# A change to a kernel

A Trainium2 kernel in raw Bass. Each change is traced through the code before it is run; then its result is given, and at the end why.

## The inputs

From the reference program:

~~~python
kernel_name = 'mk_gnn_preln_d2_gnn_r8_7b52c6'
~~~

The reference program's inputs, by name, type and shape:

~~~text
x: float32 [6250, 128]
src: int32 [100000]
dst: int32 [100000]
edge_attr_128: float32 [100000, 128]
L0_gnn_W1_nbr: float32 [128, 128]
L0_gnn_W1_root: float32 [128, 128]
L0_gnn_b1: float32 [128]
L0_gnn_W2_nbr: float32 [128, 128]
L0_gnn_W2_root: float32 [128, 128]
L0_gnn_b2: float32 [128]
L1_gnn_W: float32 [256, 384]
L1_gnn_b: float32 [256]
L1_gnn_gamma: float32 [256]
L1_gnn_beta: float32 [256]
~~~

## The kernel

This version passes the check below. Parts that the changes do not touch are left out, as marked.

~~~python
import concourse.bass as bass
from concourse import mybir
from contextlib import ExitStack
def build_gnn(nc, x, src_cols, dst_cols, src_rows, dst_rows, edge_t, w1n, w1r, w2n, w2r, b1, b2,
              wab, wc, lb, gamma_beta, out, edges):
    F32, BF16, I32, I16 = mybir.dt.float32, mybir.dt.bfloat16, mybir.dt.int32, mybir.dt.int16
    ALU = mybir.AluOpType
    ACT = mybir.ActivationFunctionType
    AX = mybir.AxisListType
    ds = bass.ds
    P = 128
    NP, F = x.shape
    NT = NP // P
    NB = 7
    NI = NT // NB
    GT = 4
    GE = GT * P
    NG = edge_t.shape[0]
    TILES = NG * GT
    E = edges
    SL = 4
    ITER = NG // SL
    ACC_OF = [n % 5 for n in range(SL * GT - 1)] + [5]
    ACCS = max(ACC_OF) + 1
    H2 = 2 * F
    F3 = 3 * F
    EPS = 1e-5
    SUBS = [(0, 3), (3, 5), (5, 7)]
    CH = len(SUBS) * NI
    assert NI * NB == NT and ITER * SL == NG and NG % 4 == 0 and NT == ITER
    HALF = NG // 2
    ctx = ExitStack()
    with ctx:
        def sb(name, shape, dt=F32):
            return ctx.enter_context(nc.sbuf_tensor(name, shape, dt))
        def dram(name, shape, dt=F32):
            return nc.dram_tensor(name, shape, dt).ap()
        def sem(name):
            return ctx.enter_context(nc.semaphore(name))
        h_tab = [dram("h0_tab", (NP, F3), BF16), dram("h1_tab", (NP, F3), BF16)]
        p_tab = dram("p_tab", (NP, H2))
        z_tab = dram("z_tab", (NG, P, 2 * GE))
        acc_tab = [dram(f"acc{k}_tab", (NP + P, F)) for k in range(ACCS)]
# ... lines 44 to 46 left out
        X = sb("X", [P, NT, F])
        H = sb("H", [P, NT, F])
        Q = sb("Q", [P, 3, NT, H2], BF16)
# ... lines 50 to 55 left out
        WAB = sb("WAB", [P, 2 * H2])
        WC = sb("WC", [P, H2])
        B1, B2 = sb("B1", [P, F]), sb("B2", [P, F])
        LB = sb("LB", [P, 2])
        GB = sb("GB", [P, 4])
# ... lines 61 to 68 left out
        cnt = sb("cnt", [P, TILES])
        inv_deg = sb("inv_deg", [P, NT])
        ones = sb("ones", [P, P])
        ones_bf = sb("ones_bf", [P, P], BF16)
        bn = sb("bn", [P, 24])
        ARENA = 11776
        arena = sb("arena", [P, ARENA])
        q_space = Q[:].rearrange("p a b c -> p (a b c)").bitcast(F32)
        def carve(space, at, *shape, dt=F32):
            n = 1
            for d in shape:
                n *= d
            w = n if dt in (F32, I32) else n // 2
            assert at + w <= space.shape[1], (at, w)
            v = space[:, at:at + w]
            if dt != F32:
                v = v.bitcast(dt)
            if len(shape) == 2:
                v = v.rearrange("p (a b) -> p a b", a=shape[0])
            elif len(shape) == 3:
                v = v.rearrange("p (a b c) -> p a b c", a=shape[0], b=shape[1])
            return v, at + w
        AGG, _ = carve(arena, 0, NT, F + 1)
# ... lines 92 to 107 left out
        zero, a = carve(q_space, a, F)
        stat, a = carve(q_space, a, 6, NT)
        o_s, a = carve(q_space, a, 2, NB * F)
        rest, a = carve(q_space, a, 3, NB * F)
        parts, _ = carve(q_space, a, 5, NB * F3, dt=BF16)
        a = a + 3 * NB * F3 // 2
        rows, a = carve(q_space, a, SL * GT, F3, dt=BF16)
        onehot, a = carve(q_space, a, 2, GE, dt=BF16)
        s16, a = carve(q_space, a, 2, GE, dt=I16)
        junk, a = carve(q_space, a, 2, P)
        hs, a = carve(q_space, a, F)
# ... lines 119 to 127 left out
        PS = ctx.enter_context(nc.psum_tensor("PS", [P, 8, 512], F32))
        def pair_sums(bank, cols):
            return PS[:, ds(bank, 1), cols].rearrange("p a f -> p (a f)")
        def banks(n):
            return PS[:, n:n + 2, :].rearrange("p a b -> p (a b)")[:, 0:NB * F]
        def bc(ap, n):
            return ap.unsqueeze(2).to_broadcast([ap.shape[0], ap.shape[1], n])
        def rep(ap, n):
            return ap.unsqueeze(1).to_broadcast([ap.shape[0], n, ap.shape[1]])
        class Sems:
            pass
        def ring(name, n):
            return [sem(f"{name}{k}") for k in range(n)]
        def split_sems(k, name):
            k.source = sem(f"{name}_source")
            k.part, k.rest = ring(f"{name}_part", 3), ring(f"{name}_rest", 2)
            k.stored = ring(f"{name}_stored", 5)
        def norm_sems(k, name):
            k.centred, k.squared = sem(f"{name}_centred"), sem(f"{name}_squared")
            k.squares_used = sem(f"{name}_squares_used")
            k.var, k.root = sem(f"{name}_var"), sem(f"{name}_root")
# ... lines 149 to 154 left out
        floats_ready = sem("floats_ready")
        chain = sem("dve_chain")
        ln = Sems()
        split_sems(ln, "ln")
        norm_sems(ln, "ln")
        agg_zeroed = sem("agg_zeroed")
        rows_landed = ring("rows_landed", SL)
        conv, node = [], []
        for c in range(2):
# ... lines 164 to 169 left out
            n = Sems()
            n.product = sem(f"node{c}_product")
            if c == 0:
                split_sems(n, "node0")
            else:
                norm_sems(n, "node1")
                n.x_ready, n.h_ready, n.stored = sem("node1_x_ready"), sem("node1_h_ready"), sem("node1_stored")
# ... lines 177 to 183 left out
        pq.part, pq.rest = ring("pq_part", 3), ring("pq_rest", 2)
# ... lines 185 to 190 left out
        norm.ready = sem("norm_ready")
# ... lines 192 to 202 left out
        def stepper(eng, s, base=0):
            n = [0]
            def step(ins):
                n[0] += 1
                ins.then_inc(s, 1)
                eng.wait_ge(s, base + n[0])
            step.n = n
            return step
        def windows(eng, g):
            word = nc.values_load(words[0:1, ds(g, 1)], engines=(eng.engine,), min_val=0,
                                  max_val=64 * (NT - 1) + NT - 1,
                                  skip_runtime_bounds_check_because="dst lies in the padded nodes")
            return eng.snap(word // 64), eng.snap(word % 64 + 1)
        def window(w):
            return nc.s_assert_within(w, 0, NT - 1,
                                      skip_runtime_bounds_check_because="dst lies in the padded nodes")
        def tick(eng, reg):
            eng.reg_add(reg, reg, 1)
            return eng.snap(reg, min_val=1, max_val=NG * NT)
        def in_turn(eng, lag, body):
            for s in range(SL):
                body(0, s)
            with eng.Fori(1, ITER) as i:
                for s in range(SL):
                    body(i, s)
            for s in range(lag):
                body(ITER, s)
        def back(i, s, n):
            i, s = (i, s - n) if s >= n else (i - 1, s - n + SL)
            if isinstance(i, int) and not 0 <= i < ITER:
                return None
            return i, s
        def rows_of(tab, i):
            return tab[ds(i * (NB * P), NB * P), :].rearrange("(j p) f -> p j f", p=P)
        def runs_of(tab, i):
            return tab[i * (NB * P):(i + 1) * (NB * P), :].rearrange("(p j) f -> p (j f)", j=NB)
        def row16(tab, g):
            return tab[ds(g, 1), :].to_broadcast([P, GE])
        def square(tab, g):
            return tab[ds(g, 1)].rearrange("a p e -> (a p) e")
        def node_tiles(t, i):
            return t[:, i * NB:(i + 1) * NB, :].rearrange("p a b -> p (a b)")
        def as_tiles(ap):
            return ap.rearrange("p (a b) -> p a b", b=F)
        def part(i, j):
            return parts[:, i % 5, :].rearrange("p (a b) -> p a b", b=F3)[:, :, j * F:(j + 1) * F]
        def pq_tiles(c):
            j0, j1 = SUBS[c % len(SUBS)]
            return c // len(SUBS) * NB + j0, j1 - j0
        def pq_bank(c, half):
            b = 2 + 3 * (c % 2)
            return PS[:, b:b + pq_tiles(c)[1], half * H2:(half + 1) * H2]
        def q_part(c, j):
            t, n = pq_tiles(c)
            return Q[:, j, t:t + n, :]
        def q_rest(c):
            return qr[:, c % 2, 0:pq_tiles(c)[1] * H2].rearrange("p (a b) -> p a b", b=H2)
        def all_stored(eng, ring):
            for q in range(len(ring)):
                eng.wait_ge(ring[q], 16 * len(range(q, NI, len(ring))))
        block = ctx.enter_context(nc.Block())
        @block.sync
        def _(sp):
            for i in range(NI):
                sp.dma_start(X[:, i * NB:(i + 1) * NB, :], rows_of(x, i)).then_inc(in_x[i], 16)
            sp.dma_start(dr_i[0:HALF], dst_rows.rearrange("(p c) e -> p c e", c=2)).then_inc(in_idx, 16)
            sp.dma_start(sr_i[0:HALF], src_rows.rearrange("(p c) e -> p c e", c=2)).then_inc(in_idx, 16)
# ... lines 270 to 275 left out
            def zero_rows(i):
                for k in range(2, ACCS):
                    sp.dma_start(acc_tab[k][ds(i * P, P), :], zero).then_inc(acc_zeroed, 16)
            def store_parts(k, tab):
                for i in range(NI):
                    sp.wait_ge(k.part[2], i + 1)
                    sp.dma_start(rows_of(tab, i), parts[:, i % 5, :].rearrange("p (j f) -> p j f", f=F3)
                                 ).then_inc(k.stored[i % 5], 16)
            def load_src(c):
                with sp.Fori(0, ITER) as i:
                    for j in range(2):
                        sp.wait_ge(conv[c].counted, i * (2 * GT) + (j + 1) * GT)
                        sp.dma_start(s16[:, j, :], row16(src16_tab, i * SL + 2 * j + c)
                                     ).then_inc(conv[c].s16_landed[j], 16)
                    if c == 0:
                        zero_rows(i)
            store_parts(ln, h_tab[0])
            sp.wait_ge(natural_ready, 3)
            sp.dma_start(dst16_tab.rearrange("(p c) e -> p c e", c=2), dr16[0:HALF]).then_inc(natural_stored, 16)
            sp.dma_start(src16_tab.rearrange("(p c) e -> p c e", c=2), sr16[0:HALF]).then_inc(natural_stored, 16)
# ... lines 296 to 299 left out
            for k in range(ACCS):
                sp.dma_start(acc_tab[k][NP:NP + P, :], zero).then_inc(acc_zeroed, 16)
            load_src(0)
            store_parts(node[0], h_tab[1])
            load_src(1)
            for i in range(NI):
                sp.wait_ge(node[1].x_ready, i + 1)
                sp.dma_start(rows_of(acc_tab[0], i), X[:, i * NB:(i + 1) * NB, :]).then_inc(node[1].stored, 16)
            for i in range(NI + 1):
                if i < NI:
                    sp.wait_ge(node[1].h_ready, i + 1)
                    sp.dma_start(rows_of(acc_tab[1], i), H[:, i * NB:(i + 1) * NB, :]).then_inc(node[1].stored, 16)
                if i >= 1:
                    sp.wait_ge(pq.p_ready, len(SUBS) * i)
                    sp.dma_start(rows_of(p_tab, i - 1), p_s[:, (i - 1) % 2, :].rearrange("p (j f) -> p j f", f=H2)
                                 ).then_inc(pq.p_stored[(i - 1) % 2], 16)
            def load_edges(g, s):
                sp.dma_start(ebuf[:, s, :], square(edge_t, g)).then_inc(p1.edges_landed[s], 16)
                sp.dma_start(d16[:, s, :], row16(dst16_tab, g)).then_inc(p1.edges_landed[s], 16)
            all_stored(sp, pq.p_stored)
            sp.wait_ge(pq.part[2], CH)
            for s in range(SL):
                load_edges(s, s)
            def edges_in_z_out(i, s):
                g = i * SL + s
                if not (isinstance(i, int) and i == ITER - 1):
                    sp.wait_ge(p1.done, g + SL + 1)
                    load_edges(g + SL, s)
                sp.wait_ge(p1.z_ready, g + SL + 1)
                sp.dma_start(square(z_tab, g), zb[:, s, :]).then_inc(p1.z_stored[s], 16)
# ... lines 330 to 344 left out
            def store_out(i):
                q = i % 3
                sp.wait_ge(fin_step, (ACCS - 1) * (i + 1))
                sp.dma_start(runs_of(out, i), fin[:, q, 0:NB * F]).then_inc(fin_out[q], 16)
# ... lines 349 to 361 left out
        def _(pool):
            nc.gpsimd.iota(iota_i[:], pattern=[[1, F]], base=0, channel_multiplier=0).then_inc(iota_done, 1)
            nc.gpsimd.iota(win_i[:, 0, :], pattern=[[-P, NT]], base=0, channel_multiplier=0).then_inc(iota_done, 1)
            nc.gpsimd.iota(win_i[:, 1, :], pattern=[[P, NT]], base=0, channel_multiplier=1).then_inc(iota_done, 1)
            nc.gpsimd.memset(zero, 0.0).then_inc(zero_ready, 1)
            nc.gpsimd.memset(ones[:], 1.0)
            nc.gpsimd.memset(ones_bf[:], 1.0)
            nc.gpsimd.memset(AGG, 0.0).then_inc(agg_zeroed, 1)
            def gather_all(n, table, buf, width, freed, before):
                for g in range(NG):
                    s = g % SL
                    if g >= SL:
                        pool.wait_ge(freed, before + g - SL + 1)
                        pool.sem_inc(wait_done, 1)
                    for k in range(GT):
                        t = g * GT + k
                        nc.gpsimd.indirect_dma_start(buf[:, s * GT + k, 0:width], None, table,
                                                     bass.IndirectOffsetOnAxis(src_i[:, t:t + 1], 0)
                                                     ).then_inc(rows_landed[s], 16)
            pool.wait_ge(in_idx, 64)
            all_stored(pool, ln.stored)
            gather_all(0, h_tab[0], rows, F3, conv[0].group_done, 0)
            pool.wait_ge(node[0].part[0], NI)
            nc.gpsimd.memset(AGG, 0.0).then_inc(agg_zeroed, 1)
            all_stored(pool, node[0].stored)
            gather_all(1, h_tab[1], rows, F3, conv[1].group_done, 0)
            all_stored(pool, pq.p_stored)
            gather_all(2, p_tab, prow, H2, p1.done, SL)
            def scatter(i, s):
                g = i * SL + s
                pool.wait_ge(p2.drow_ready, g + 3)
                if s == 1 and i >= 1:
                    pool.wait_ge(p2.scattered[ACCS - 1], i * 16)
                for k in range(GT):
                    n = s * GT + k
                    acc = ACC_OF[n]
                    before = ACC_OF[:n].count(acc)
                    if i >= 1 or before:
                        pool.wait_ge(p2.scattered[acc], (i * ACC_OF.count(acc) + before) * 16)
                    pool.sem_inc(p2.drow_free if k == GT - 1 else wait_done, 1)
                    nc.gpsimd.indirect_dma_start(acc_tab[acc],
                                                 bass.IndirectOffsetOnAxis(scat_i[:, g * GT + k:g * GT + k + 1], 0),
                                                 drow[:, s, k * F:(k + 1) * F], None,
                                                 compute_op=ALU.add).then_inc(p2.scattered[acc], 16)
            pool.wait_ge(node[1].stored, 16 * 2 * NI)
            pool.sem_inc(p2.drow_free, SL - 2)
            for i in range(ITER):
# ... lines 409 to 411 left out
        def _(act):
            def squares(k):
                for i in range(NI):
                    act.wait_ge(k.centred, i + 1)
                    if i >= 2:
                        act.wait_ge(k.squares_used, i - 1)
                    nc.scalar.activation(o_s[:, i % 2, :], node_tiles(H, i), ACT.Square).then_inc(k.squared, 1)
                act.wait_ge(k.var, 1)
                nc.scalar.activation(stat[:, 3, :], stat[:, 2, :], ACT.Sqrt).then_inc(k.root, 1)
            def split(k, relu_of=None):
                for i in range(NI + 2):
                    if i < NI:
                        act.wait_ge(k.source, i + 1)
                        if i >= 5:
                            act.wait_ge(k.stored[i % 5], 16 * (i // 5))
                        out = part(i, 0)
                        if relu_of is None:
                            nc.scalar.copy(out, as_tiles(node_tiles(H, i))).then_inc(k.part[0], 1)
                        else:
                            nc.scalar.activation(node_tiles(H, i), relu_of[:, i % 2, :], ACT.Relu)
                            nc.scalar.activation(out, as_tiles(relu_of[:, i % 2, :]), ACT.Relu).then_inc(k.part[0], 1)
                    for j in (1, 2):
                        if 0 <= i - j < NI:
                            act.wait_ge(k.rest[j - 1], i - j + 1)
                            nc.scalar.copy(part(i - j, j), as_tiles(rest[:, (i - j) % 3, :])).then_inc(k.part[j], 1)
            squares(ln)
            split(ln)
            for c in range(2):
                k, n = conv[c], node[c]
                if c == 0:
                    act.wait_ge(in_idx, 64)
                    nc.scalar.copy(dr16[0:HALF], dr_i[0:HALF]).then_inc(natural_ready, 1)
                    nc.scalar.copy(sr16[0:HALF], sr_i[0:HALF]).then_inc(natural_ready, 1)
                    nc.scalar.copy(src_f[:], src_i[:])
                    nc.scalar.copy(dst_f[:], dst_i).then_inc(floats_ready, 1)
                with act.Fori(0, ITER) as i:
                    act.wait_ge(n.root_turned, i + 1)
# ... lines 449 to 451 left out
                    act.wait_ge(n.root_turned, i + 2)
                    nc.scalar.copy(hst, PS[:, 2, 0:F]).then_inc(n.root_lhs, 1)
                    act.wait_ge(n.root_product, i + 1)
                    act.sem_inc(wait_done, 1)
                    nc.scalar.copy((H if c == 0 else X)[:, ds(i, 1), :].rearrange("p a f -> p (a f)"),
                                   PS[:, 3, 0:F]).then_inc(n.root_done, 1)
                if c == 0:
                    split(n, relu_of=o_s)
                else:
                    squares(n)
            def turned_h(i):
                act.wait_ge(pq.turned, i + 1)
                if i >= 2:
                    act.wait_ge(pq.product, len(SUBS) * (i - 1))
                nc.scalar.copy(ht[:, i % 2, :], banks(0)).then_inc(pq.evicted, 1)
            def second_part(c):
                act.wait_ge(pq.rest[0], c + 1)
                nc.scalar.copy(q_part(c, 1), q_rest(c)).then_inc(pq.part[1], 1)
            turned_h(0)
            for c in range(CH):
# ... lines 472 to 475 left out
                nc.scalar.copy(p_s[:, i % 2, j0 * H2:j1 * H2].rearrange("p (j f) -> p j f", f=H2), pq_bank(c, 0)
                               ).then_inc(pq.p_ready, 1)
                nc.scalar.copy(q_part(c, 0), pq_bank(c, 1)).then_inc(pq.part[0], 1)
                if j0 == 0 and i + 1 < NI:
                    turned_h(i + 1)
# ... lines 481 to 483 left out
            def evict(i, s):
                g = i * SL + s
                act.wait_ge(p1.done, g + SL + 1)
                if not (isinstance(i, int) and i == 0):
                    act.wait_ge(p1.z_stored[s], i * 16)
                    act.wait_ge(p1.stats_done, g - SL + 1)
                for h in range(2):
                    ins = nc.scalar.activation(zb[:, s, h * GE:(h + 1) * GE], PS[:, 2 * s + h, :], ACT.Identity,
                                               bias=LB[:, h:h + 1])
                ins.then_inc(p1.z_ready, 1)
# ... lines 494 to 499 left out
            def softened(i, s):
                g = i * SL + s
                act.wait_ge(p2.abs_ready, g + 1)
                nc.scalar.activation(soft[:, s, :], soft[:, s, :], ACT.Exp, scale=-1.0).then_inc(p2.act_step, 1)
                act.wait_ge(p2.act_step, g + 1)
                nc.scalar.activation(soft[:, s, :], soft[:, s, :], ACT.Ln, bias=1.0).then_inc(p2.ln_ready, 1)
            def gate(i, s):
                g = i * SL + s
                act.wait_ge(p2.soft_ready, g + SL + 1)
                nc.scalar.activation(soft[:, s, 0:GE], soft[:, s, 0:GE], ACT.Exp, scale=-1.0
                                     ).then_inc(p2.gate_ready, 1)
            def take_msg(i, s):
                g, q = i * SL + s, s % 2
                act.wait_ge(p2.turned, g + 3)
                act.wait_ge(p2.merged, g + 1)
                nc.scalar.copy(msg[:, q, :], PS[:, 2 + q, :]).then_inc(p2.msg_ready, 1)
            def take_sums(i, s):
                g = i * SL + s
                act.wait_ge(p2.merged, g + 3)
                act.wait_ge(p2.drow_free, g + 1)
                nc.scalar.copy(drow[:, s, :], PS[:, 4 + s % 2, :]).then_inc(p2.drow_ready, 1)
            def pass2(i, s):
                for n, stage in ((0, softened), (1, gate), (3, take_msg), (4, take_sums)):
                    at = back(i, s, n)
                    if at:
                        stage(*at)
            nc.scalar.preload_act_table_set("natural_log_exp_and_others")
            act.wait_ge(norm.ready, 1)
            act.sem_inc(p2.msg_ready, 2)
            act.sem_inc(p2.drow_ready, 2)
            in_turn(act, 4, pass2)
        @block.vector
        def _(dve):
# ... lines 533 to 537 left out
            step(v.tensor_copy(wpos[:], win_i[:, 1, :]))
            step(v.tensor_scalar(ident[:], iota[:], wpos[:, 0:1], None, ALU.is_equal))
            v.tensor_scalar(lower[:], iota[:], wpos[:, 0:1], None, ALU.is_lt).then_inc(consts, 1)
            def split(k, combine=None):
                for i in range(NI + 2):
                    if combine and i < NI:
                        combine(i)
                    for j in (0, 1):
                        n = i - j - (1 if combine else 0)
                        if not 0 <= n < NI:
                            continue
                        dve.wait_ge(k.part[j], n + 1)
                        if j == 0 and n >= 3:
                            dve.wait_ge(k.part[2], n - 2)
                        if j == 1:
                            dve.wait_ge(k.rest[0], n + 1)
                        v.tensor_tensor(as_tiles(rest[:, n % 3, :]),
                                        as_tiles(rest[:, n % 3, :] if j else node_tiles(H, n)), part(n, j),
                                        ALU.subtract).then_inc(k.rest[j], 1)
            def inverse_root(step, var, root, inv, tmp):
                step(v.reciprocal(inv, root))
                step(v.tensor_tensor(tmp, inv, inv, ALU.mult))
                step(v.tensor_tensor(tmp, tmp, var, ALU.mult))
                step(v.tensor_scalar(tmp, tmp, -0.5, 1.5, ALU.mult, ALU.add))
                step(v.tensor_tensor(inv, inv, tmp, ALU.mult))
            def row_sum(i):
                return v.tensor_reduce(stat[:, 0, i * NB:(i + 1) * NB], X[:, i * NB:(i + 1) * NB, :], AX.X, ALU.add)
            def layer_norm(k, out_ready):
                step(v.tensor_scalar(stat[:, 1, :], stat[:, 0, :], -1.0 / F, None, ALU.mult))
                for i in range(NI + 1):
                    if i < NI:
                        t = slice(i * NB, (i + 1) * NB)
                        v.tensor_tensor(H[:, t, :], X[:, t, :], bc(stat[:, 1, t], F), ALU.add).then_inc(k.centred, 1)
                    if i >= 1:
                        dve.wait_ge(k.squared, i)
                        v.tensor_reduce(stat[:, 0, (i - 1) * NB:i * NB], as_tiles(o_s[:, (i - 1) % 2, :]), AX.X, ALU.add
                                        ).then_inc(k.squares_used, 1)
                dve.wait_ge(k.squares_used, NI)
                v.tensor_scalar(stat[:, 2, :], stat[:, 0, :], 1.0 / F, EPS, ALU.mult, ALU.add).then_inc(k.var, 1)
                dve.wait_ge(k.root, 1)
                inverse_root(step, stat[:, 2, :], stat[:, 3, :], stat[:, 4, :], stat[:, 5, :])
                for i in range(NI):
                    t = slice(i * NB, (i + 1) * NB)
                    v.scalar_tensor_tensor(H[:, t, :], H[:, t, :], 0.0, bc(stat[:, 4, t], F), ALU.max, ALU.mult
                                           ).then_inc(out_ready, 1)
                    yield i
            for i in range(NI):
                dve.wait_ge(in_x[i], 16)
                step(row_sum(i))
            for i in layer_norm(ln, ln.source):
                pass
            split(ln)
            dve.wait_ge(in_idx, 64)
            d = dr_i[0:HALF]
            step(v.tensor_reduce(gmn_i[0:HALF], d, AX.X, ALU.min))
# ... lines 593 to 597 left out
            def add_sums(k, n, w):
                dve.wait_ge(k.sum_ready, n)
                dve.wait_ge(k.sum_added, n)
                cols = slice(0, F + 1) if k is conv[0] else slice(0, F)
                a = AGG[:, ds(w, 1), cols].rearrange("p a b -> p (a b)")
                v.tensor_tensor(a, a, pair_sums((n + 1) % 2, cols), ALU.add).then_inc(k.sum_added, 1)
            def sum_by_window(k, g, pair, before):
                lo, hi = windows(dve, g)
                with dve.Fori(lo, hi) as w:
                    n, w = tick(dve, pair), window(w)
                    v.scalar_tensor_tensor(onehot[:, ds(n % 2, 1), :].rearrange("p a (t b) -> p (a t) b", b=P),
                                           bc(dst_f[:, ds(g * GT, GT)], P), wneg[:, ds(w, 1)],
                                           rep(iota[:], GT), ALU.add, ALU.is_equal).then_inc(k.onehot_ready, 1)
                    add_sums(k, n, dve.snap(before, min_val=0, max_val=NT - 1))
                    dve.reg_mov(before, w)
            def count_repeats(k, g, j, i):
                dve.wait_ge(k.s16_landed[j], i * 16 + 16)
                for t in range(GT):
                    dve.wait_ge(k.counted, i * (2 * GT) + j * GT + t + 2 * GT - 1)
                    v.scalar_tensor_tensor(junk[:, t % 2, :], s16[:, j, t * P:(t + 1) * P],
                                           src_f[:, ds(g * GT + t, 1)], lower[:], ALU.is_equal, ALU.mult,
                                           accum_out=cnt[:, ds(g * GT + t, 1)]).then_inc(k.counted, 1)
# ... lines 620 to 622 left out
            for c in range(2):
# ... lines 624 to 628 left out
                dve.reg_mov(before, 0)
                v.memset(PS[:, 0, 0:F + 1], 0.0).then_inc(k.sum_ready, 1)
                dve.sem_inc(k.counted, 2 * GT)
                with dve.Fori(0, ITER) as i:
# ... lines 633 to 651 left out
                def combine(i):
                    t = slice(i * NB, (i + 1) * NB)
                    dve.wait_ge(n.product, i + 1)
                    if c == 0 and i >= 2:
                        dve.wait_ge(n.part[0], i - 1)
                    o = as_tiles(o_s[:, i % 2, :])
                    step(v.tensor_tensor(o, as_tiles(banks(4 + i % 2 * 2)), bc(inv_deg[:, t], F), ALU.mult))
                    if c == 0:
                        v.tensor_tensor(o, o, H[:, t, :], ALU.add).then_inc(n.source, 1)
                    else:
                        v.tensor_tensor(X[:, t, :], o, X[:, t, :], ALU.add).then_inc(n.x_ready, 1)
                        dve.wait_ge(n.x_ready, i + 1)
                        step(row_sum(i))
                if c == 0:
                    split(n, combine)
            for i in range(NI):
                combine(i)
            def rests(c):
                if c < CH:
                    dve.wait_ge(pq.part[0], c + 1)
                    if c >= 2:
                        dve.wait_ge(pq.part[2], c - 1)
                    v.tensor_tensor(q_rest(c), pq_bank(c, 1), q_part(c, 0), ALU.subtract).then_inc(pq.rest[0], 1)
                if c >= 1:
                    dve.wait_ge(pq.part[1], c)
                    dve.wait_ge(pq.rest[0], c)
                    v.tensor_tensor(q_rest(c - 1), q_rest(c - 1), q_part(c - 1, 1), ALU.subtract
                                    ).then_inc(pq.rest[1], 1)
                    dve.wait_ge(pq.rest[1], c)
                    v.tensor_copy(q_part(c - 1, 2), q_rest(c - 1)).then_inc(pq.part[2], 1)
            for i in layer_norm(node[1], node[1].h_ready):
                if i >= 2:
# ... lines 684 to 687 left out
            def onehot_by_window(i, s, pair):
                lo, hi = windows(dve, i * SL + s)
                dve.wait_ge(p1.edges_landed[s], i * 32 + 32)
                with dve.Fori(lo, hi) as w:
                    m, w = tick(dve, pair), window(w)
                    dve.wait_ge(p1.oht_used, m)
                    v.tensor_scalar(oht[:, ds(m % 2, 1), :].rearrange("p a e -> p (a e)"), d16[:, s, :],
                                    wpos[:, ds(w, 1)], None, ALU.is_equal).then_inc(p1.oht_ready, 1)
            def count_z(g, s, valid=GE):
                dve.wait_ge(p1.z_ready, g + SL + 1)
                for h in range(2):
                    ins = v.bn_stats(stats[:, h, ds(g, 1), :].rearrange("p a b -> p (a b)"),
                                     zb[:, s, h * GE:h * GE + valid])
                ins.then_inc(p1.stats_done, 1)
# ... lines 702 to 705 left out
            def pass1(i, s):
                if back(i, s, 0):
                    onehot_by_window(i, s, pair)
                at = back(i, s, 1)
                if at:
                    g = at[0] * SL + at[1]
                    count_z(g, at[1], E - g * GE if isinstance(g, int) and g == NG - 1 else GE)
# ... lines 713 to 726 left out
            def take_z(i, s):
                g = i * SL + s
                dve.wait_ge(p2.z_in[s], i * 32 + 32)
                v.tensor_scalar(zin[:, s, 0:GE], zin[:, s, 0:GE], bn[:, 12:13], bn[:, 13:14], ALU.mult, ALU.add
                                ).then_inc(p2.dve_step, 1)
                v.tensor_scalar(zin[:, s, GE:2 * GE], zin[:, s, GE:2 * GE], bn[:, 9:10], bn[:, 11:12],
                                ALU.mult, ALU.add).then_inc(p2.dve_step, 1)
                dve.wait_ge(p2.dve_step, g * 2 + 2)
                v.tensor_scalar(soft[:, s, :].bitcast(I32), zin[:, s, :].bitcast(I32), 0x7FFFFFFF, None,
                                ALU.bitwise_and).then_inc(p2.abs_ready, 1)
            def soften(i, s):
                g = i * SL + s
                dve.wait_ge(p2.ln_ready, g + 1)
                v.scalar_tensor_tensor(soft[:, s, :], zin[:, s, :], 0.0, soft[:, s, :], ALU.max, ALU.add
                                       ).then_inc(p2.soft_ready, 1)
            def message(i, s):
                g, q = i * SL + s, s % 2
                dve.wait_ge(p2.merged, g + 1)
                v.tensor_tensor(same[:, q, :].rearrange("p (a b) -> p a b", b=P),
                                s16b[:, s, :].rearrange("p (a b) -> p a b", b=P),
                                bc(src_f[:, ds(g * GT, GT)], P), ALU.is_equal).then_inc(p2.same_ready, 1)
                dve.wait_ge(p2.gate_ready, g + 1)
                dve.wait_ge(p2.turned, g + 1)
                v.tensor_tensor(msg_t[:, q, :], soft[:, s, 0:GE], soft[:, s, GE:2 * GE], ALU.mult
                                ).then_inc(p2.msg_t_ready, 1)
            def pass2(i, s):
                for n, stage in ((0, take_z), (1, soften), (2, message)):
                    at = back(i, s, n)
                    if at:
                        stage(*at)
# ... lines 757 to 769 left out
        def _(pe):
# ... lines 771 to 775 left out
            def place(b, j):
                return PS[:, b + j // 4, (j % 4) * F:(j % 4 + 1) * F]
            for c in range(2):
# ... lines 779 to 783 left out
                with pe.Fori(0, ITER) as i:
                    for s in range(SL):
                        lo, hi = windows(pe, i * SL + s)
                        pe.wait_ge(rows_landed[s], i * (16 * GT) + 16 * GT * (c * ITER + 1))
                        with pe.Fori(lo, hi):
                            m = tick(pe, pair)
                            pe.wait_ge(k.onehot_ready, m)
                            pe.wait_ge(k.sum_added, m)
                            hot = onehot[:, ds(m % 2, 1), :].rearrange("p a e -> p (a e)")
                            for t in range(GT):
                                for j in (2, 1, 0):
                                    ins = mm(pair_sums(m % 2, slice(0, F)), rows[:, s * GT + t, j * F:(j + 1) * F],
                                             hot[:, t * P:(t + 1) * P],
                                             start=t == 0 and j == 2, stop=t == GT - 1 and j == 0,
                                             skip_group_check=True)
                            for t in range(GT if c == 0 else 0):
                                ins = mm(pair_sums(m % 2, slice(F, F + 1)), hot[:, t * P:(t + 1) * P], ones_bf[:, 0:1],
                                         start=t == 0, stop=t == GT - 1, skip_group_check=True)
                            ins.then_inc(k.sum_ready, 1)
                        mm(PS[:, 7, 0:1], ones_bf[:], ones_bf[:, 0:1], start=True, stop=True).then_inc(k.group_done, 1)
                        if s == 0:
                            pe.wait_ge(n.root_staged, i + 1)
                            turn(PS[:, 2, 0:F], hs, ident[:]).then_inc(n.root_turned, 1)
                        elif s == 2:
                            pe.wait_ge(n.root_lhs, i + 1)
                            mm(PS[:, 3, 0:F], hst, wr[:], start=True, stop=False)
                            ins = mm(PS[:, 3, 0:F], ones[0:1, :], b[0:1, :], start=False, stop=c == 0)
                            if c == 1:
                                ins = mm(PS[:, 3, 0:F], ident[:], X[:, ds(i, 1), :].rearrange("p a f -> p (a f)"),
                                         start=False, stop=True)
                            ins.then_inc(n.root_product, 1)
                tick(pe, pair)
                pe.wait_ge(k.sum_added, tick(pe, pair))
                for i in range(NI):
                    if i >= 2:
                        pe.wait_ge(node[0].source if c == 0 else node[1].x_ready, i - 1)
                    for j in range(NB):
                        ins = mm(place(4 + i % 2 * 2, j), AGG[:, i * NB + j, 0:F], wn[:], start=True, stop=True)
                    ins.then_inc(n.product, 1)
            def turn_h(i):
                pe.wait_ge(node[1].h_ready, i + 1)
                if i >= 1:
                    pe.wait_ge(pq.evicted, i)
                for j in range(NB):
                    ins = turn(place(0, j), H[:, i * NB + j, :], ident[:])
                ins.then_inc(pq.turned, 1)
            turn_h(0)
            for c in range(CH):
# ... lines 832 to 872 left out
            def turn_msg(i, s):
                g, q = i * SL + s, s % 2
                pe.wait_ge(p2.msg_t_ready, g + 3)
                pe.wait_ge(p2.msg_ready, g + 1)
                for t in range(GT):
                    ins = turn(PS[:, 2 + q, t * P:(t + 1) * P], msg_t[:, q, t * P:(t + 1) * P], ident[:])
                ins.then_inc(p2.turned, 1)
            def merge(i, s):
                g, q = i * SL + s, s % 2
                pe.wait_ge(p2.msg_ready, g + 3)
                pe.wait_ge(p2.same_ready, g + SL + 1)
                pe.wait_ge(p2.drow_ready, g + 1)
                for t in range(GT):
                    c = slice(t * P, (t + 1) * P)
                    ins = mm(PS[:, 4 + q, c], same[:, q, c], msg[:, q, c], start=True, stop=True)
                ins.then_inc(p2.merged, 1)
            def pass2(i, s):
                for n, stage in ((0, turn_msg), (1, merge)):
                    at = back(i, s, n)
                    if at:
                        stage(*at)
# ... lines 894 to 897 left out
def kernel(x, src, dst, edge_attr_128, L0_gnn_W1_nbr, L0_gnn_W1_root, L0_gnn_b1, L0_gnn_W2_nbr,
# ... lines 899 to 903 left out
    P, GE = 128, 512
    N, F = x.shape
    E = src.shape[0]
    NP = -(-N // P) * P
    NG = -(-E // GE)
    EP = NG * GE
    def c(a):
        return np.ascontiguousarray(np.asarray(a))
    def padded(a, n, fill):
        a = np.asarray(a)
        return np.concatenate([a, np.full((n - a.shape[0],) + a.shape[1:], fill, a.dtype)])
    sp, dp = padded(src, EP, N), padded(dst, EP, N)
# ... lines 916 to 929 left out
    args = {n: nc.dram_tensor(f"in_{n}", a.shape, mybir.dt.from_np(a.dtype), kind="ExternalInput").ap()
            for n, a in arrays.items()}
    out = nc.dram_tensor("out", (NP, F), mybir.dt.float32, kind="ExternalOutput").ap()
# ... lines 933 to 936 left out
~~~

## The check

Each version is built for the chip and then run in the instruction-level simulator with its race detector on. The run must end, and the outputs must be finite and agree with the reference within bounds. A version can fail by a data race, a semaphore race, a deadlock, NaN or inf, wrong values, a read of memory that it has not written, or a refusal by the build. The simulator fills memory that was never written with NaN and refuses most reads of bytes that still belong to an earlier tile. The race detector takes semaphore waits and drains, with what follows from them, as order. Queue order serves between TensorE's matmuls and transposes, except in the row-tile case below; on another engine it does not order a compute instruction's write after an earlier compute instruction's read, whatever the distance. It also counts as data races, when nothing orders them, two engines on one PSUM bank and 32-partition quadrant, reads included; two matmuls from different row tiles of one tiling mode into one bank and quadrant; and two Pool instructions in which different Q7 cores both read or both write the same 16 partitions, the cores being counted from each operand's start partition. A wait on an engine's compute instruction covers its earlier compute instructions. Most reads of SBUF or PSUM bytes last written under another tensor's name are refused, padding included.

## Change 1, to the kernel above

~~~diff
--- before.py
+++ after.py
@@ -23,7 +23,6 @@
     ACC_OF = [n % 5 for n in range(SL * GT - 1)] + [5]
     ACCS = max(ACC_OF) + 1
     H2 = 2 * F
-    F3 = 3 * F
     EPS = 1e-5
     SUBS = [(0, 3), (3, 5), (5, 7)]
     CH = len(SUBS) * NI
@@ -37,7 +36,7 @@
             return nc.dram_tensor(name, shape, dt).ap()
         def sem(name):
             return ctx.enter_context(nc.semaphore(name))
-        h_tab = [dram("h0_tab", (NP, F3), BF16), dram("h1_tab", (NP, F3), BF16)]
+        h_tab = [dram("h0_tab", (NP, F)), dram("h1_tab", (NP, F))]
         p_tab = dram("p_tab", (NP, H2))
         z_tab = dram("z_tab", (NG, P, 2 * GE))
         acc_tab = [dram(f"acc{k}_tab", (NP + P, F)) for k in range(ACCS)]
@@ -69,7 +68,6 @@
         cnt = sb("cnt", [P, TILES])
         inv_deg = sb("inv_deg", [P, NT])
         ones = sb("ones", [P, P])
-        ones_bf = sb("ones_bf", [P, P], BF16)
         bn = sb("bn", [P, 24])
         ARENA = 11776
         arena = sb("arena", [P, ARENA])
@@ -108,11 +106,8 @@
         zero, a = carve(q_space, a, F)
         stat, a = carve(q_space, a, 6, NT)
         o_s, a = carve(q_space, a, 2, NB * F)
-        rest, a = carve(q_space, a, 3, NB * F)
-        parts, _ = carve(q_space, a, 5, NB * F3, dt=BF16)
-        a = a + 3 * NB * F3 // 2
-        rows, a = carve(q_space, a, SL * GT, F3, dt=BF16)
-        onehot, a = carve(q_space, a, 2, GE, dt=BF16)
+        rows, a = carve(q_space, a, SL * GT, F)
+        onehot, a = carve(q_space, a, 2, GE)
         s16, a = carve(q_space, a, 2, GE, dt=I16)
         junk, a = carve(q_space, a, 2, P)
         hs, a = carve(q_space, a, F)
@@ -138,10 +133,8 @@
             pass
         def ring(name, n):
             return [sem(f"{name}{k}") for k in range(n)]
-        def split_sems(k, name):
-            k.source = sem(f"{name}_source")
-            k.part, k.rest = ring(f"{name}_part", 3), ring(f"{name}_rest", 2)
-            k.stored = ring(f"{name}_stored", 5)
+        def table_sems(k, name):
+            k.source, k.h_ready, k.stored = sem(f"{name}_source"), sem(f"{name}_h_ready"), sem(f"{name}_stored")
         def norm_sems(k, name):
             k.centred, k.squared = sem(f"{name}_centred"), sem(f"{name}_squared")
             k.squares_used = sem(f"{name}_squares_used")
@@ -155,7 +148,7 @@
         floats_ready = sem("floats_ready")
         chain = sem("dve_chain")
         ln = Sems()
-        split_sems(ln, "ln")
+        table_sems(ln, "ln")
         norm_sems(ln, "ln")
         agg_zeroed = sem("agg_zeroed")
         rows_landed = ring("rows_landed", SL)
@@ -170,7 +163,7 @@
             n = Sems()
             n.product = sem(f"node{c}_product")
             if c == 0:
-                split_sems(n, "node0")
+                table_sems(n, "node0")
             else:
                 norm_sems(n, "node1")
                 n.x_ready, n.h_ready, n.stored = sem("node1_x_ready"), sem("node1_h_ready"), sem("node1_stored")
@@ -244,8 +237,6 @@
             return t[:, i * NB:(i + 1) * NB, :].rearrange("p a b -> p (a b)")
         def as_tiles(ap):
             return ap.rearrange("p (a b) -> p a b", b=F)
-        def part(i, j):
-            return parts[:, i % 5, :].rearrange("p (a b) -> p a b", b=F3)[:, :, j * F:(j + 1) * F]
         def pq_tiles(c):
             j0, j1 = SUBS[c % len(SUBS)]
             return c // len(SUBS) * NB + j0, j1 - j0
@@ -276,11 +267,10 @@
             def zero_rows(i):
                 for k in range(2, ACCS):
                     sp.dma_start(acc_tab[k][ds(i * P, P), :], zero).then_inc(acc_zeroed, 16)
-            def store_parts(k, tab):
+            def store_h(ready, k, tab):
                 for i in range(NI):
-                    sp.wait_ge(k.part[2], i + 1)
-                    sp.dma_start(rows_of(tab, i), parts[:, i % 5, :].rearrange("p (j f) -> p j f", f=F3)
-                                 ).then_inc(k.stored[i % 5], 16)
+                    sp.wait_ge(ready, i + 1)
+                    sp.dma_start(rows_of(tab, i), H[:, i * NB:(i + 1) * NB, :]).then_inc(k.stored, 16)
             def load_src(c):
                 with sp.Fori(0, ITER) as i:
                     for j in range(2):
@@ -289,7 +279,7 @@
                                      ).then_inc(conv[c].s16_landed[j], 16)
                     if c == 0:
                         zero_rows(i)
-            store_parts(ln, h_tab[0])
+            store_h(ln.source, ln, h_tab[0])
             sp.wait_ge(natural_ready, 3)
             sp.dma_start(dst16_tab.rearrange("(p c) e -> p c e", c=2), dr16[0:HALF]).then_inc(natural_stored, 16)
             sp.dma_start(src16_tab.rearrange("(p c) e -> p c e", c=2), sr16[0:HALF]).then_inc(natural_stored, 16)
@@ -300,7 +290,7 @@
             for k in range(ACCS):
                 sp.dma_start(acc_tab[k][NP:NP + P, :], zero).then_inc(acc_zeroed, 16)
             load_src(0)
-            store_parts(node[0], h_tab[1])
+            store_h(node[0].h_ready, node[0], h_tab[1])
             load_src(1)
             for i in range(NI):
                 sp.wait_ge(node[1].x_ready, i + 1)
@@ -365,7 +355,6 @@
             nc.gpsimd.iota(win_i[:, 1, :], pattern=[[P, NT]], base=0, channel_multiplier=1).then_inc(iota_done, 1)
             nc.gpsimd.memset(zero, 0.0).then_inc(zero_ready, 1)
             nc.gpsimd.memset(ones[:], 1.0)
-            nc.gpsimd.memset(ones_bf[:], 1.0)
             nc.gpsimd.memset(AGG, 0.0).then_inc(agg_zeroed, 1)
             def gather_all(n, table, buf, width, freed, before):
                 for g in range(NG):
@@ -379,12 +368,12 @@
                                                      bass.IndirectOffsetOnAxis(src_i[:, t:t + 1], 0)
                                                      ).then_inc(rows_landed[s], 16)
             pool.wait_ge(in_idx, 64)
-            all_stored(pool, ln.stored)
-            gather_all(0, h_tab[0], rows, F3, conv[0].group_done, 0)
-            pool.wait_ge(node[0].part[0], NI)
+            pool.wait_ge(ln.stored, 16 * NI)
+            gather_all(0, h_tab[0], rows, F, conv[0].group_done, 0)
+            pool.wait_ge(node[0].h_ready, NI)
             nc.gpsimd.memset(AGG, 0.0).then_inc(agg_zeroed, 1)
-            all_stored(pool, node[0].stored)
-            gather_all(1, h_tab[1], rows, F3, conv[1].group_done, 0)
+            pool.wait_ge(node[0].stored, 16 * NI)
+            gather_all(1, h_tab[1], rows, F, conv[1].group_done, 0)
             all_stored(pool, pq.p_stored)
             gather_all(2, p_tab, prow, H2, p1.done, SL)
             def scatter(i, s):
@@ -418,24 +407,7 @@
                     nc.scalar.activation(o_s[:, i % 2, :], node_tiles(H, i), ACT.Square).then_inc(k.squared, 1)
                 act.wait_ge(k.var, 1)
                 nc.scalar.activation(stat[:, 3, :], stat[:, 2, :], ACT.Sqrt).then_inc(k.root, 1)
-            def split(k, relu_of=None):
-                for i in range(NI + 2):
-                    if i < NI:
-                        act.wait_ge(k.source, i + 1)
-                        if i >= 5:
-                            act.wait_ge(k.stored[i % 5], 16 * (i // 5))
-                        out = part(i, 0)
-                        if relu_of is None:
-                            nc.scalar.copy(out, as_tiles(node_tiles(H, i))).then_inc(k.part[0], 1)
-                        else:
-                            nc.scalar.activation(node_tiles(H, i), relu_of[:, i % 2, :], ACT.Relu)
-                            nc.scalar.activation(out, as_tiles(relu_of[:, i % 2, :]), ACT.Relu).then_inc(k.part[0], 1)
-                    for j in (1, 2):
-                        if 0 <= i - j < NI:
-                            act.wait_ge(k.rest[j - 1], i - j + 1)
-                            nc.scalar.copy(part(i - j, j), as_tiles(rest[:, (i - j) % 3, :])).then_inc(k.part[j], 1)
             squares(ln)
-            split(ln)
             for c in range(2):
                 k, n = conv[c], node[c]
                 if c == 0:
@@ -456,7 +428,9 @@
                     nc.scalar.copy((H if c == 0 else X)[:, ds(i, 1), :].rearrange("p a f -> p (a f)"),
                                    PS[:, 3, 0:F]).then_inc(n.root_done, 1)
                 if c == 0:
-                    split(n, relu_of=o_s)
+                    for i in range(NI):
+                        act.wait_ge(n.source, i + 1)
+                        nc.scalar.activation(node_tiles(H, i), o_s[:, i % 2, :], ACT.Relu).then_inc(n.h_ready, 1)
                 else:
                     squares(n)
             def turned_h(i):
@@ -538,22 +512,6 @@
             step(v.tensor_copy(wpos[:], win_i[:, 1, :]))
             step(v.tensor_scalar(ident[:], iota[:], wpos[:, 0:1], None, ALU.is_equal))
             v.tensor_scalar(lower[:], iota[:], wpos[:, 0:1], None, ALU.is_lt).then_inc(consts, 1)
-            def split(k, combine=None):
-                for i in range(NI + 2):
-                    if combine and i < NI:
-                        combine(i)
-                    for j in (0, 1):
-                        n = i - j - (1 if combine else 0)
-                        if not 0 <= n < NI:
-                            continue
-                        dve.wait_ge(k.part[j], n + 1)
-                        if j == 0 and n >= 3:
-                            dve.wait_ge(k.part[2], n - 2)
-                        if j == 1:
-                            dve.wait_ge(k.rest[0], n + 1)
-                        v.tensor_tensor(as_tiles(rest[:, n % 3, :]),
-                                        as_tiles(rest[:, n % 3, :] if j else node_tiles(H, n)), part(n, j),
-                                        ALU.subtract).then_inc(k.rest[j], 1)
             def inverse_root(step, var, root, inv, tmp):
                 step(v.reciprocal(inv, root))
                 step(v.tensor_tensor(tmp, inv, inv, ALU.mult))
@@ -586,7 +544,6 @@
                 step(row_sum(i))
             for i in layer_norm(ln, ln.source):
                 pass
-            split(ln)
             dve.wait_ge(in_idx, 64)
             d = dr_i[0:HALF]
             step(v.tensor_reduce(gmn_i[0:HALF], d, AX.X, ALU.min))
@@ -653,7 +610,7 @@
                     t = slice(i * NB, (i + 1) * NB)
                     dve.wait_ge(n.product, i + 1)
                     if c == 0 and i >= 2:
-                        dve.wait_ge(n.part[0], i - 1)
+                        dve.wait_ge(n.h_ready, i - 1)
                     o = as_tiles(o_s[:, i % 2, :])
                     step(v.tensor_tensor(o, as_tiles(banks(4 + i % 2 * 2)), bc(inv_deg[:, t], F), ALU.mult))
                     if c == 0:
@@ -662,10 +619,8 @@
                         v.tensor_tensor(X[:, t, :], o, X[:, t, :], ALU.add).then_inc(n.x_ready, 1)
                         dve.wait_ge(n.x_ready, i + 1)
                         step(row_sum(i))
-                if c == 0:
-                    split(n, combine)
-            for i in range(NI):
-                combine(i)
+                for i in range(NI):
+                    combine(i)
             def rests(c):
                 if c < CH:
                     dve.wait_ge(pq.part[0], c + 1)
@@ -791,16 +746,14 @@
                             pe.wait_ge(k.sum_added, m)
                             hot = onehot[:, ds(m % 2, 1), :].rearrange("p a e -> p (a e)")
                             for t in range(GT):
-                                for j in (2, 1, 0):
-                                    ins = mm(pair_sums(m % 2, slice(0, F)), rows[:, s * GT + t, j * F:(j + 1) * F],
-                                             hot[:, t * P:(t + 1) * P],
-                                             start=t == 0 and j == 2, stop=t == GT - 1 and j == 0,
-                                             skip_group_check=True)
+                                ins = mm(pair_sums(m % 2, slice(0, F)), rows[:, s * GT + t, :],
+                                         hot[:, t * P:(t + 1) * P], start=t == 0, stop=t == GT - 1,
+                                         skip_group_check=True)
                             for t in range(GT if c == 0 else 0):
-                                ins = mm(pair_sums(m % 2, slice(F, F + 1)), hot[:, t * P:(t + 1) * P], ones_bf[:, 0:1],
+                                ins = mm(pair_sums(m % 2, slice(F, F + 1)), hot[:, t * P:(t + 1) * P], ones[:, 0:1],
                                          start=t == 0, stop=t == GT - 1, skip_group_check=True)
                             ins.then_inc(k.sum_ready, 1)
-                        mm(PS[:, 7, 0:1], ones_bf[:], ones_bf[:, 0:1], start=True, stop=True).then_inc(k.group_done, 1)
+                        mm(PS[:, 7, 0:1], ones[:], ones[:, 0:1], start=True, stop=True).then_inc(k.group_done, 1)
                         if s == 0:
                             pe.wait_ge(n.root_staged, i + 1)
                             turn(PS[:, 2, 0:F], hs, ident[:]).then_inc(n.root_turned, 1)
~~~

### Trace

1. The diff, in order.
   - `F3` goes, and `h_tab` becomes fp32 `(NP, F)`.
   - `ones_bf`, `rest` and `parts` go. `rows` and `onehot` become fp32, so later carves of `q_space` move.
   - `split_sems` becomes `table_sems`: `source`, `h_ready` and one `stored`. The helper `part` goes.
   - SP: `store_h` sends H itself to the tables, after `ln.source` or `node[0].h_ready`.
   - Pool: the `ones_bf` memset goes, the waits become `stored >= 16 * NI` and `h_ready >= NI`, and the gather width is F.
   - Scalar: both `split` calls go. A Relu loop writes H and increments `h_ready`.
   - Vector: `split` goes, `combine` waits on `h_ready`, and its loop now runs inside the `c` loop.
   - PE: one fp32 matmul per tile in place of three, with `ones` for counts and for `group_done`.

2. Space and carve. F is 128, since `place` puts four tiles in a 512-column bank. Removed words are 3·7·128 = 2688 for `rest` and 3·7·384/2 = 4032 for the advance of `parts`. `rows` goes from 16·384/2 = 3072 to 16·128 = 2048. `onehot` goes from 512 to 1024. The carve shrinks by 7232 words, so space closes. `zero`, `stat` and `o_s` keep their places. The carves on lines 119 to 127 are left out, so their new neighbours cannot be listed.

3. Are the new matmul operands legal and written? Stationary `rows[:, s*GT+t, :]` is [128,128] fp32, moving `hot` is [128,128] fp32, and the output is 128 columns of bank m%2. The count group opens in the same bank after the first group has ended. The Trainium skill's PSUM page says that `first_mm` clears bits and not data, so the finished sums stay. `ones` is memset before the old `ones_bf`, so an order that covered the latter covers it. This closes.

4. Table values. H holds `max(.,0)` times the inverse root, and `store_h` puts exactly those fp32 rows in the table. The former three bf16 parts summed to nearly the same number. Row width F matches `rows[..., 0:width]`. No value is lost.

5. Semaphore counts. `ln.stored` receives NI increments of 16 and is only waited on at 16·NI. No intermediate value is used, so engine completions from several DMAs cannot satisfy it early. `node[0].stored` is the same. `h_ready` reaches NI, and `combine(i)` waits for i−1 from i = 2: `combine(2)` reuses `o_s[0]` after `h_ready >= 1`, the Relu of tile group 0. There is no cycle, since the Relu of group i waits only for `source` i+1.

6. Does Scalar overwrite H while the layer-norm store is still reading it? In conv 0 `nc.scalar.copy(H[:, ds(i,1), :])` follows `root_product >= i+1`. PE issues that product at s = 2, after `rows_landed[2]`. The gathers come after Pool's `ln.stored >= 16*NI`. So every store has finished reading H, and SP had waited for every `ln.source`. Closed for i = 0, a middle i and the last.

7. Conv 1's AGG memset: `h_ready >= NI` follows `source` NI, which follows `product` NI, so PE has finished with AGG. Bank 7 is written by `group_done` only after `rows_landed`, which follows `node[0].stored` in full, hence after all `combine` reads of banks 4 to 7. Both close.

8. The removed Scalar `split(ln)` carried waits: `act.wait_ge(k.source, i + 1)` for all i, plus those on `k.rest` and, for i >= 5, on `k.stored`. What on Scalar still depended on them? After `squares(ln)` Scalar has waited for `k.var >= 1` and issued the Sqrt. It then waits for `in_idx >= 64` and does the index copies. None of these follows the final `scalar_tensor_tensor(H[:, t, :], ...)` of `layer_norm`, which Vector issues only after `k.root`.

9. Next comes the root loop. It begins with `act.wait_ge(n.root_turned, i + 1)`, then lines 449 to 451 (left out), then `act.wait_ge(n.root_turned, i + 2)`. The only visible increment of `root_turned` is PE's turn of `hs`, after `root_staged >= i+1`. With i = 0 the first wait needs 1 before any turn, and the second needs 2, so one increment must be given in advance. The place between the waits is where `hs` is staged; nothing visible writes `hs` or increments `root_staged` elsewhere. The node term needs the root input H, so the staging reads H tile i. Those lines and PE's 779 to 783 are not printed; this reading is inferred from the two waits around them.

10. Trip i = 1: the staging follows `root_turned >= 2`, which is PE's turn at group 0. That turn came after `rows_landed[0]`, hence after `ln.stored` and every `ln.source`, so tile 1 is ordered. The last trip is the same.

11. Trip i = 0: the staging follows only the advance increment. Before the change Scalar had itself waited for `ln.source` up to NI and so was ordered with tile 0. Now Vector must run five `inverse_root` steps and the first multiply after `root`, while Scalar goes on from its Sqrt. Before its read of H tile 0 Scalar itself has no printed wait on `ln.source`, which Vector's write of that tile increments. PE's `rows_landed` waits lie later and cannot help a read that precedes the first turn. A wait before the unseen advance increment could close this.

12. Is conv 1 open in the same way? Tile 0 of H is written by Scalar's Relu of group 0. Scalar's wait for `source >= 3` follows Vector's `h_ready >= 1`, so with NI at least 3 it is covered. Later tiles follow `root_turned` through `rows_landed` and Pool's `h_ready >= NI`. Closed. The node-1 rewrite of H follows conv 1's gathers, hence `node[0].stored`.

13. Weighing. Values, counts, space and the H stores hold. The open place is Scalar's first root staging, which lost `ln.source` along with `split(ln)`. If nothing unseen orders them, a detector that works by order would report Vector's write of H tile 0 against Scalar's read, whatever the timing. The forecast is a data race, with doubt because the staging lines and the advance increment are left out.

Verdict before the run: it fails with a data race (chance of passing: 37 in 100).

### Result

The version was refused by the build.

~~~text
AssertionError: a register-held lhsT / LDWEIGHTS address is not supported with float32 operands
  line 886, in kernel: build_gnn(nc, edges=E, out=out, **args)
  line 724, in build_gnn: @block.tensor
  line 753, in _: ins = mm(pair_sums(m % 2, slice(F, F + 1)), hot[:, t * P:(t + 1) * P], ones[:, 0:1],
~~~

## Trying a fix

The message refuses a float32 `lhsT` whose address sits in a register. The call is the count matmul, at its line 753. Its stationary operand is `hot[:, t * P:(t + 1) * P]`, and `hot` starts at `ds(m % 2, 1)`, with `m` from `tick`. The diff's `onehot, a = carve(q_space, a, 2, GE)` made it float32. The sum matmul escapes because there `hot` moves and `rows` is stationary at a static address; the other printed float32 stationaries are static too. The count needs destinations on output partitions, so the operands cannot simply swap. The repair needs a bf16 stationary of the same 0 and 1: the upper half of fp32 1.0, 0x3F80, is bf16 1.0. Separately, trace steps 8 to 11 leave Scalar unordered after `ln.source`; one wait replaces what `split(ln)` gave.

~~~diff
--- before.py
+++ after.py
@@ -409,4 +409,5 @@
                 nc.scalar.activation(stat[:, 3, :], stat[:, 2, :], ACT.Sqrt).then_inc(k.root, 1)
             squares(ln)
+            act.wait_ge(ln.source, NI)
             for c in range(2):
                 k, n = conv[c], node[c]
@@ -729,4 +730,6 @@
             pe.wait_ge(in_w, 160)
             pe.wait_ge(words_in, 16)
+            hot_bf = onehot.rearrange("p a e -> p (a e)").bitcast(BF16).rearrange("p (a e b) -> p a e b", a=2, b=2)
+            one_bf = ones[:, 0:1].bitcast(BF16)[:, 1:2]
             def place(b, j):
                 return PS[:, b + j // 4, (j % 4) * F:(j % 4 + 1) * F]
@@ -751,5 +754,6 @@
                                          skip_group_check=True)
                             for t in range(GT if c == 0 else 0):
-                                ins = mm(pair_sums(m % 2, slice(F, F + 1)), hot[:, t * P:(t + 1) * P], ones[:, 0:1],
+                                ins = mm(pair_sums(m % 2, slice(F, F + 1)),
+                                         hot_bf[:, ds(m % 2, 1), t * P:(t + 1) * P, 1].rearrange("p a e -> p (a e)"), one_bf,
                                          start=t == 0, stop=t == GT - 1, skip_group_check=True)
                             ins.then_inc(k.sum_ready, 1)
~~~

The count matmul now takes bf16 operands, the kind it had before the change, and reads exact 0 and 1 from the upper halves of `onehot` and `ones`. The fp32 sums, carves and semaphore counts stay. Scalar's added wait cannot block, since Vector reaches `ln.source` NI after `root` alone. The risks are the step-2 view of the stationary operand, its rearrangement with a register start, and an order that rests on left-out lines. A pass is more likely than not. Chance of passing: 76 in 100.

The patched version passed the check.

The run confirms that the bf16 views build and that the outputs are within bounds; the patched version was not run on a chip. They cure the refusal and keep the fp32 tables and sums. `act.wait_ge(ln.source, NI)` had no run alone. Calling Scalar unordered was a guess at left-out lines, so the wait may be more order than needed, and it gives up overlap of Scalar's next work with Vector's last H writes. The `ones_bf` tile could have stayed in place of the view of `ones`, but not in place of the view of `onehot`, the float32 stationary that the message refuses.

## Why change 1 failed

The build's message gives the deciding rule: a stationary operand with a register-held address may not be float32. Before the change the count matmul had the same register address, but its operands were BF16, and that protected it. The fixed addresses of `rows` and of `ones[:]` in `group_done` keep those matmuls within the rule as fp32.

On a chip. The build refuses this version, so no program exists and nothing reaches a chip.

The trace in hindsight. Step 3 went wrong. It judged the operands of the sums matmul by shape and dtype, and then treated the count group only for its bank and for when `ones` is written. It never wrote down that `hot` is stationary there. The printed `ds(m % 2, 1)` shows the register, and the changed carve shows the dtype. The limit itself came with the message. Step 13 carried the omission on when it named the root staging as the open place.

Steps 8 to 11 forecast a race on H tile 0 from inferred staging code. The build stopped before the race detector could judge it, and the patched version adds a wait at that place, so its pass does not show that there was a race to close.

To carry over. When a change turns a matmul operand from bf16 to fp32, list every matmul that uses it, mark in each which operand is stationary, and check whether that operand's address comes from a register, since this build refuses that combination.
